# A change to a kernel

A Trainium2 kernel in raw Bass. Each change is traced through the code before it is run; then its result is given, and at the end why.

## The inputs

From the reference program:

~~~python
kernel_name = 'mk_decoder_preln_d1_seqx_r8_d22f24'
~~~

The reference program's inputs, by name, type and shape:

~~~text
x: float32 [16, 128, 256]
ctx_1024: float32 [16, 128, 128]
fside_BxSx2_0: float32 [16, 128, 2]
L0_attn_q_w: float32 [256, 256]
L0_attn_q_b: float32 [256]
L0_attn_k_w: float32 [16, 256]
L0_attn_k_b: float32 [16]
L0_attn_v_w: float32 [16, 256]
L0_attn_v_b: float32 [16]
L0_attn_o_w: float32 [256, 256]
L0_attn_o_b: float32 [256]
L0_xattn_Wq: float32 [256, 256]
L0_xattn_Wkv: float32 [128, 512]
L0_xattn_Wout: float32 [256, 256]
L0_xattn_bout: float32 [256]
L0_ffn_router_w: float32 [16, 256]
L0_ffn_w_gate: float32 [16, 256, 176]
L0_ffn_w_up: float32 [16, 256, 176]
L0_ffn_w_down: float32 [16, 176, 256]
L0_ffn_sh_gate: float32 [256, 704]
L0_ffn_sh_up: float32 [256, 704]
L0_ffn_sh_down: float32 [704, 256]
L0_ffn_sh_gate_w: float32 [256, 1]
~~~

## The kernel

This version passes the check below. Parts that the changes do not touch are left out, as marked.

~~~python
from contextlib import ExitStack
import concourse.bass as bass
from concourse import mybir
F32 = mybir.dt.float32
F32R = mybir.dt.float32r
BF16 = mybir.dt.bfloat16
ALU = mybir.AluOpType
ACT = mybir.ActivationFunctionType
AX = mybir.AxisListType
P = 128
NB = 16
D = 256
KC = D // P
# ... lines 14 to 22 left out
VW = 32
# ... lines 24 to 27 left out
TOK = NB * P
TT = 512
NT = TOK // TT
CA, CB = 5, 6
CG = CA + CB
UG = CG * NT
NG = 2
NU = NG * UG + CB * NT
RAW = CB * P
# ... lines 37 to 42 left out
def need(eng, sem, value):
    if isinstance(value, int) and value <= 0:
        return
    eng.wait_ge(sem, value)
def valid(j, c, n):
    return not isinstance(j, int) or 0 <= 4 * j + c < n
def cap(value, most):
    return min(value, most) if isinstance(value, int) else value
def steps(eng, step, first, enter, looped, last):
    for c in range(first, enter):
        step(0, c)
    with eng.Fori(0, looped) as j:
# ... lines 55 to 58 left out
def prepare(nc, io, g, tmp):
    def sb(name, shape, dt=F32):
        return tmp.enter_context(nc.sbuf_tensor(name, shape, dt))
    def sem(name):
        return tmp.enter_context(nc.semaphore(name))
    qo_nat = sb("qo_nat", [P, 2, KC, D])
    kvr_nat = sb("kvr_nat", [NE + 1, 3, D])
    bias_row = sb("bias_row", [1, D + 96])
    qb_dh = sb("qb_dh", [1, D])
    one = sb("one", [1, 1])
    wq_nat = sb("wq_nat", [P, KC, D])
# ... lines 70 to 73 left out
    x, s1, mid, acc = g["x"], g["s1"], g["mid"], g["acc"]
    ident, nident, identb = g["ident"], g["nident"], g["identb"]
# ... lines 76 to 80 left out
    with nc.Block() as block:
        @block.sync
        def _(sp):
# ... lines 84 to 91 left out
            sp.dma_start(g["ob"][:, 0, :], io["o_b"].rearrange("(a n) -> a n", a=1).partition_broadcast(P)).then_inc(ob_in, 16)
            sp.dma_start(g["ob"][:, 1, :], io["bout"].rearrange("(a n) -> a n", a=1).partition_broadcast(P)).then_inc(ob_in, 16)
            sp.wait_ge(ob_in, 32)
        @block.scalar
        def _(act):
            act.wait_ge(rows_zero, 1)
            act.dma_start(bias_row[:, 0:D], io["q_b"].rearrange("(a n) -> a n", a=1)).then_inc(row_in, 16)
            for r in range(3):
                act.dma_start(bias_row[:, D + 32 * r:D + 32 * r + HD_A], io["k_b"].rearrange("(a n) -> a n", a=1)).then_inc(row_in, 16)
# ... lines 101 to 110 left out
        def _(pool):
            nc.gpsimd.memset(bias_row[:], 0.0).then_inc(rows_zero, 1)
            nc.gpsimd.memset(ident[:], 0.0).then_inc(cleared, 1)
# ... lines 114 to 117 left out
            for t, v in ((ident, 1.0), (nident, -1.0)):
# ... lines 119 to 125 left out
            nc.gpsimd.tensor_copy(identb[:], ident[:]).then_inc(built, 1)
# ... lines 127 to 132 left out
        def _(dve):
# ... lines 134 to 138 left out
            parts = ident[:].rearrange("p (g w) -> p g w", g=4)
            nc.vector.tensor_copy(gather, parts[:, :, 0:HD_B + 1])
            nc.vector.tensor_reduce(g["of_head"][:], ident[:].rearrange("p (r i) -> p i r", i=4), AX.X, ALU.add)
            dve.wait_ge(row_in, 80)
            nc.vector.tensor_copy(qb_dh[:].rearrange("p (d h) -> p h d", h=UH), bias_row[:, 0:D].rearrange("p (h d) -> p h d", d=HD_A)).then_inc(turned_row, 1)
# ... lines 144 to 149 left out
            nc.vector.tensor_scalar(af[:, 1, :], af[:, 0, :], 3.141592653589793 / 2, None, ALU.add).then_inc(turned, 1)
            dve.wait_ge(turned, 3)
            nc.vector.tensor_scalar(turns[:], af, 1 / (2 * 3.141592653589793), ROUND, ALU.mult, ALU.add).then_inc(turned, 1)
# ... lines 153 to 155 left out
            a1, t1 = (v.rearrange("p s b f -> p (s b f)") if v is not turns else v for v in (ang[:], turns))
            tf = turns[:].rearrange("p s n -> p (s n)")
            nc.vector.scalar_tensor_tensor(a1, tf, -TWO_PI_HI, a1, ALU.mult, ALU.add).then_inc(turned, 1)
            dve.wait_ge(turned, 6)
            nc.vector.scalar_tensor_tensor(a1, tf, -TWO_PI_LO, a1, ALU.mult, ALU.add).then_inc(consts, 1)
# ... lines 161 to 170 left out
            for k in range(KC):
                for r in range(2):
                    nc.vector.tensor_copy(g["wqT"][:, k, :].rearrange("p (d h) -> p h d", h=UH)[:, 8 * r:8 * r + 8, :],
                                          s1[:, 0, P * (2 * k + r):P * (2 * k + r) + P].rearrange("p (h d) -> p h d", d=HD_A)).then_inc(wT_out, 1)
            dve.wait_ge(wT_done, 2)
            nc.vector.tensor_copy(g["woT"][:].rearrange("p k n -> p (k n)"), s1[:, 1, :]).then_inc(wT_out, 1)
# ... lines 177 to 186 left out
        def _(pe):
            pe.wait_ge(built, 2)
            pe.wait_ge(w_in, 96)
            for i in range(2):
                for k in range(KC):
                    for r in range(2):
                        last = nc.tensor.transpose(s1[:, i, P * (2 * k + r):P * (2 * k + r) + P], qo_nat[:, i, r, P * k:P * k + P], ident[:])
                last.then_inc(wT_done, 1)
            for w in range(3):
                for k in range(KC):
                    n = NE + 1 if w == 2 else UH
                    last = nc.tensor.transpose(mid[:, 64 * w + 32 * k:64 * w + 32 * k + n], kvr_nat[0:n, w, P * k:P * k + P], ident[0:n, 0:n])
# ... lines 199 to 204 left out
            nc.tensor.matmul(acc[0:96, 2:3], bias_row[:, D:D + 96], one[:], start=True, stop=True).then_inc(wT_done, 1)
def self_attention(nc, g, tmp):
    def sb(name, shape, dt=F32):
        return tmp.enter_context(nc.sbuf_tensor(name, shape, dt))
    def sem(name):
        return tmp.enter_context(nc.semaphore(name))
    x, s1, s2, mid, acc = g["x"], g["s1"], g["s2"], g["mid"], g["acc"]
# ... lines 212 to 217 left out
    xn = sb("xn", [P, 2, D])
# ... lines 219 to 229 left out
    o = sb("o", [P, 2, D])
# ... lines 231 to 233 left out
    (init, ln_stats, ln_aggr, eps_done, rstd_done, xn_done, trx_done, xnT_done, proj_done, qkv_out, q_hi, q_split,
     k_hi, ks_done, ob_added, s1_done, max_done, mx_hi, mx_split, mT_done, mT_out, s2_done, exp_done, pv_done, sums_out, tb_done, rc_done,
     o_normed, trO_done, oT_done, out_done, x_added) = (sem("a_" + n) for n in (
        "init", "ln_stats", "ln_aggr", "eps_done", "rstd_done", "xn_done", "trx_done", "xnT_done", "proj_done", "qkv_out",
        "q_hi", "q_split", "k_hi", "ks_done", "ob_added", "s1_done", "max_done", "mx_hi", "mx_split", "mT_done", "mT_out",
        "s2_done", "exp_done", "pv_done", "sums_out", "tb_done", "rc_done", "o_normed", "trO_done", "oT_done", "out_done", "x_added"))
    AHEAD = 4
# ... lines 241 to 243 left out
    def tables(c):
        return (2 * (c + AHEAD), 2 * (c + AHEAD) + 1) if -AHEAD <= c < 0 else ()
    def at(j, c):
        return 4 * j + c, c % SLOTS, j + c // SLOTS
    with nc.Block() as block:
        @block.sync
        def _(sp):
            def step(j, c):
                if valid(j, c + 3, NB):
# ... lines 253 to 255 left out
                    for row, part in ((0, qhi), (32, qhi), (64, qlo)):
                        for k in range(KC):
                            sp.dma_start(qs[row + 8 * k:row + 8 * k + 8, s].bitcast(F32),
# ... lines 259 to 265 left out
        def _(pool):
            nc.gpsimd.memset(v[:], 1.0).then_inc(init, 1)
            def step(j, c):
                if valid(j, c + 3, NB):
# ... lines 270 to 272 left out
                    if not (isinstance(b, int) and b < 2):
                        _, s_2, r_2 = at(j, c + 1)
                        pool.wait_ge(stack_in[s_2], 16 * STACK_DMAS * (r_2 + 1))
                    nc.gpsimd.tensor_tensor(qhi[:, p].rearrange("p k t -> p (k t)"), qf[:, p].rearrange("p k t -> p (k t)"), g["zero"][:, 0:1].broadcast_to([P, D]), ALU.add).then_inc(q_hi, 1)
# ... lines 277 to 279 left out
                    if isinstance(b, int) and b == 0:
                        pool.wait_ge(init, 2)
                    nc.gpsimd.tensor_tensor(ks[0:96, s], kf[:, p], g["zero"][0:96, 0:1].broadcast_to([96, P]), ALU.add).then_inc(k_hi, 1)
                if valid(j, c + AHEAD, NB):
                    b, s, r = at(j, c + AHEAD)
                    pool.wait_ge(xn_done, b + 1)
                    nc.gpsimd.tensor_tensor(x[:, b, :], x[:, b, :], g["ob"][:, 0, :], ALU.add).then_inc(ob_added, 1)
                if valid(j, c + LN_AHEAD, NB):
                    b, s, r = at(j, c + LN_AHEAD)
                    pool.wait_ge(ln_aggr, b + 1)
                    nc.gpsimd.tensor_tensor(rstd[:, s, 0:1], mv[:, s, 1:2], g["ln_eps"][:, 0:1], ALU.add).then_inc(eps_done, 1)
# ... lines 291 to 294 left out
        def _(dve):
            nc.vector.memset(ks[:].bitcast(F32), 1.0).then_inc(init, 1)
            def step(j, c):
                moments, ahead, split, p1, done = (valid(j, c + d, NB) for d in (LN_AHEAD, AHEAD, 3, 2, -1))
                bm, sm, _ = at(j, c + LN_AHEAD)
                b, s, r = at(j, c + AHEAD)
                b1, sl1, _ = at(j, c + 2)
                b0, sl0, _ = at(j, c - 1)
                done = done and not (isinstance(b0, int) and b0 < 0)
                def row_max(n):
                    if p1:
# ... lines 306 to 308 left out
                        nc.vector.tensor_reduce(mx[:, 4 * n:4 * n + 4], s1[:, n % 2, :].rearrange("p (h k) -> p h k", h=4),
# ... lines 310 to 322 left out
                if moments:
                    if isinstance(bm, int) and bm in (0, 4):
# ... lines 325 to 344 left out
                if done:
                    dve.wait_ge(out_done, b0 + 1)
                    dve.wait_ge(ob_added, b0 + 1)
                    nc.vector.tensor_tensor(x[:, b0, :], mid[:, 0:D], x[:, b0, :], ALU.add).then_inc(x_added, 1)
# ... lines 349 to 357 left out
        def _(act):
            def step(j, c):
                def exps(u):
                    if valid(j, c, NB):
                        b, s, _ = at(j, c)
                        act.wait_ge(s2_done, 2 * b + u + 1)
                        need(act, pv_done, 2 * b + u - 1)
                        nc.scalar.activation(pt[:, u].rearrange("p h q -> p (h q)"), s2[:, u].rearrange("p a n -> p (a n)"),
                                             ACT.Exp, scale=HD_A ** -0.5).then_inc(exp_done, 1)
                if valid(j, c - 1, NB):
                    b, s, _ = at(j, c - 1)
                    act.wait_ge(pv_done, 2 * b + 2)
# ... lines 370 to 372 left out
                if valid(j, c - 1, NB):
                    b, s, _ = at(j, c - 1)
                    act.wait_ge(trO_done, b + 1)
                    nc.scalar.copy(oT[:, s % 2].rearrange("p k t -> p (k t)"), mid[:, 0:D]).then_inc(oT_done, 1)
                if valid(j, c + 1, NB):
                    b, s, _ = at(j, c + 1)
                    act.wait_ge(mT_done, b + 1)
                    if not (isinstance(b, int) and b < 2):
# ... lines 381 to 384 left out
                if valid(j, c + AHEAD, NB):
                    b, s, _ = at(j, c + AHEAD)
                    p = s % 2
                    act.wait_ge(trx_done, b + 1)
                    nc.scalar.copy(xnT[:, p].rearrange("p k t -> p (k t)"), mid[:, 0:D]).then_inc(xnT_done, 1)
                    act.wait_ge(proj_done, b + 1)
                    need(act, q_split, b - 1)
                    need(act, ks_done, b - 1)
                    if isinstance(b, int) and b == 0:
                        act.wait_ge(init, 2)
# ... lines 395 to 400 stand in the diff
                    nc.scalar.copy(rope[:, n // 4, 4 * (n % 4):4 * (n % 4) + 4, :].rearrange("p b t -> p (b t)"),
                                   s2[:, n % 2, 0, :]).then_inc(tab_out, 1)
            steps(act, step, -LN_AHEAD, 1, 2, NB)
        @block.tensor
        def _(pe):
            def step(j, c):
                b1, sl1, r1 = at(j, c + 2)
                b2, sl2, r2 = at(j, c)
                b0, sl0, _ = at(j, c - 1)
                b3, sl3, _ = at(j, c + AHEAD)
                ahead, p1, pm, p2, done = (valid(j, c + d, NB) for d in (AHEAD, 2, 1, 0, -1))
                def scores(n):
# ... lines 413 to 418 left out
                    nc.tensor.matmul(s1[:, n % 2, :], g["identb"][:], g["mask_q"][:], start=True, stop=False)
                    for h in range(4):
                        last = nc.tensor.matmul(s1[:, n % 2, P * h:P * h + P], qs[0:MROW, sl1, 4 * n + h, :], ks[0:MROW, sl1, :],
                                                start=False, stop=(h == 3))
                    last.then_inc(s1_done, 1)
                def shifted(u):
                    if not p2:
                        return
                    if u == 0:
                        pe.wait_ge(mrow_in[sl2], 16 * (r2 + 1))
                        if isinstance(b2, int) and b2 == 0:
                            pe.wait_ge(tab_out, 8)
                    need(pe, exp_done, 2 * b2 + u - 1)
                    for q in range(2):
                        nc.tensor.matmul(s2[:, u, q, :], g["identb"][:], g["mask_k"][:], start=True, stop=False)
                        last = nc.tensor.matmul(s2[:, u, q, :], ks[:, sl2, :], qs[:, sl2, 8 * u + 4 * q:8 * u + 4 * q + 4, :],
                                                start=False, stop=True)
                    last.then_inc(s2_done, 1)
                def values(u):
                    if not p2:
                        return
                    pe.wait_ge(exp_done, 2 * b2 + u + 1)
                    if u == 0:
                        need(pe, o_normed, b2)
                        pe.wait_ge(mT_out, cap(b2 + 2, NB))
                    for q in range(2):
                        row = VW * (2 * u + q)
                        last = nc.tensor.matmul(acc[row:row + VW, :], v[:, sl2, :], pt[:, u, 4 * q:4 * q + 4, :], start=True, stop=True)
                    last.then_inc(pv_done, 1)
                def turn_x():
                    if ahead:
                        pe.wait_ge(xn_done, b3 + 1)
                        need(pe, qkv_out, b3)
                        need(pe, x_added, b3 - AHEAD)
                        for k in range(KC):
                            last = nc.tensor.transpose(mid[:, P * k:P * k + P], xn[:, sl3 % 2, P * k:P * k + P], g["ident"][:])
                        last.then_inc(trx_done, 1)
                    for n in tables(c):
                        pe.wait_ge(widened, 2 * n + 2)
                        need(pe, tab_out, n - 1)
                        for q in range(4):
                            last = nc.tensor.transpose(s2[:, n % 2, 0, P * q:P * q + P], wide[:, n % 2, q, :], g["ident"][:])
# ... lines 461 to 478 left out
                if done:
                    pe.wait_ge(sums_out, b0 + 1)
                    for i in range(4):
                        last = nc.tensor.transpose(acc[:, P * i:P * i + P], sums[:, P * i:P * i + P], g["ident"][:])
# ... lines 483 to 485 left out
                if done:
                    pe.wait_ge(o_normed, b0 + 1)
                    pe.wait_ge(qkv_out, cap(b0 + AHEAD + 1, NB))
                    for k in range(KC):
                        last = nc.tensor.transpose(mid[:, P * k:P * k + P], o[:, sl0 % 2, P * k:P * k + P], g["ident"][:])
                    last.then_inc(trO_done, 1)
                if pm:
                    pe.wait_ge(mx_split, b2 + 2)
                    need(pe, o_normed, b2)
                    if isinstance(b2, int) and b2 <= 0:
                        need(pe, mT_out, b2 + 1)
                    nc.tensor.matmul(acc[0:32, 384:512], mxs[:, (sl2 + 1) % 2].rearrange("p a h -> p (a h)"), g["nident"][:],
                                     start=True, stop=True).then_inc(mT_done, 1)
                shifted(1)
                if done:
                    pe.wait_ge(oT_done, b0 + 1)
                    for k in range(KC):
                        last = nc.tensor.matmul(mid[:, 0:D], oT[:, sl0 % 2, k, :], g["woT"][:, k, :], start=(k == 0), stop=(k == KC - 1))
                    last.then_inc(out_done, 1)
                values(0)
# ... lines 506 to 514 stand in the diff
        return tmp.enter_context(nc.sbuf_tensor(name, shape, dt))
    def sem(name):
        return tmp.enter_context(nc.semaphore(name))
    x, s1, s2, mid, acc = g["x"], g["s1"], g["s2"], g["mid"], g["acc"]
    NUNIT = 2 * NB
    QK = 4 * P
    kst, of_head = g["kst"], g["of_head"]
    qst = sb("b_qst", [MROW, SLOTS, 4, P], F32R)
    q_spread = sb("b_q_spread", [MROW + 2, 2, UH, P], F32R)
# ... lines 524 to 528 left out
    xn = sb("b_xn", [P, 2, D])
# ... lines 530 to 542 left out
    o = sb("b_o", [P, 2, D])
# ... lines 544 to 548 left out
    (init, ln_stats, ln_aggr, eps_done, rstd_done, xn_done, trx_done, xcT_done, qk_done, qk_swapped, qk_out, sin_done,
     turned, qk_hi, qk_lo, ob_added, v_done, v_out, s1_done, max_done, mx_hi, mx_split, mT_done, mT_out, s2_done, exp_done,
     q_spread_a, q_spread_p, k_spread_p, k_spread_v, sums_out, tb_done, pv_done, rc_done, o_normed, trO_done, oT_done, out_done, x_added) = (sem("b_s_" + n) for n in (
        "init", "ln_stats", "ln_aggr", "eps_done", "rstd_done", "xn_done", "trx_done", "xcT_done", "qk_done", "qk_swapped",
        "qk_out", "sin_done", "turned", "qk_hi", "qk_lo", "ob_added", "v_done", "v_out", "s1_done", "max_done", "mx_hi",
        "mx_split", "mT_done", "mT_out", "s2_done", "exp_done", "q_spread_a", "q_spread_p", "k_spread_p", "k_spread_v", "sums_out", "tb_done", "pv_done", "rc_done", "o_normed", "trO_done", "oT_done",
# ... lines 555 to 564 left out
    def k_spread_half(eng, ops, j, c, u, done):
# ... lines 566 to 568 left out
        eng.wait_ge(k_in[s], 16 * TERMS * (r + 1))
        need(eng, s1_done, 4 * b - 4)
# ... lines 571 to 573 left out
    with nc.Block() as block:
# ... lines 575 to 604 left out
        def _(pool):
            nc.gpsimd.memset(v[:], 1.0).then_inc(init, 1)
            def step(j, c):
# ... lines 608 to 626 left out
                if c % 2 and has(j, c + LN_AHEAD):
                    b, p = batch(j, c + LN_AHEAD)
                    pool.wait_ge(ln_aggr, b + 1)
                    nc.gpsimd.tensor_tensor(rstd[:, p, 0:1], mv[:, p, 1:2], g["ln_eps"][:, 0:1], ALU.add).then_inc(eps_done, 1)
# ... lines 631 to 633 left out
                    nc.gpsimd.tensor_tensor(x[:, b, :], x[:, b, :], g["ob"][:, 1, :], ALU.add).then_inc(ob_added, 1)
            steps(pool, step, FIRST, ENTER, LOOPED, LAST)
        @block.vector
        def _(dve):
            def step(j, c):
# ... lines 639 to 641 left out
                def row_max(n):
                    if p1:
# ... lines 644 to 646 left out
                        nc.vector.tensor_reduce(mx[:, 4 * n:4 * n + 4], s1[:, n % 2, :].rearrange("p (h k) -> p h k", h=4),
# ... lines 648 to 661 left out
                if not even and has(j, c + TURN_AHEAD):
# ... lines 663 to 665 left out
                    nc.vector.tensor_tensor(by_cos[:], by_cos[:], by_sin[:], ALU.add).then_inc(turned, 1)
# ... lines 667 to 676 left out
                if not even and has(j, c - 3) and has(j, c - 2):
# ... lines 678 to 680 left out
                    nc.vector.tensor_tensor(x[:, b0, :], mid[:, 0:D], x[:, b0, :], ALU.add).then_inc(x_added, 1)
# ... lines 682 to 701 left out
        def _(act):
            def step(j, c):
                even = c % 2 == 0
                def exps(u):
                    if has(j, c):
                        b, s, _ = at(j, c)
                        act.wait_ge(s2_done, 2 * b + u + 1)
                        need(act, pv_done, 2 * b + u - 1)
                        nc.scalar.activation(pt[:, u].rearrange("p h q -> p (h q)"), s2[:, u].rearrange("p a n -> p (a n)"),
# ... lines 711 to 722 left out
                if has(j, c - 1):
                    b, s, _ = at(j, c - 1)
                    act.wait_ge(pv_done, 2 * b + 2)
                    need(act, tb_done, b)
                    nc.scalar.copy(sums[:], acc[:]).then_inc(sums_out, 1)
                if even and has(j, c + V_AHEAD):
                    b, p = batch(j, c + V_AHEAD)
                    act.wait_ge(v_done, b + 1)
                    if isinstance(b, int) and b == 0:
                        act.wait_ge(init, 1)
                    nc.scalar.copy(v[:, p, :, 0:HD_B], mid[:, 0:D].rearrange("p (h d) -> p h d", h=NH_B)).then_inc(v_out, 1)
# ... lines 734 to 736 left out
                if not even and has(j, c - 3) and has(j, c - 2):
                    b, p = batch(j, c - 3)
                    act.wait_ge(trO_done, b + 1)
                    nc.scalar.copy(oT[:, p].rearrange("p k t -> p (k t)"), mid[:, 0:D]).then_inc(oT_done, 1)
                if not even and has(j, c + TURN_AHEAD):
                    b, p = batch(j, c + TURN_AHEAD)
                    act.wait_ge(turned, b + 1)
                    if not (isinstance(b, int) and b < 2):
# ... lines 745 to 753 left out
                if has(j, c + 1):
                    b, s, _ = at(j, c + 1)
                    act.wait_ge(mT_done, b + 1)
                    if not (isinstance(b, int) and b < 2):
# ... lines 758 to 770 left out
        def _(pe):
            def step(j, c):
# ... lines 773 to 778 left out
                def scores(n):
# ... lines 780 to 787 left out
                    nc.tensor.matmul(s1[:, n % 2, :], qst[:, sl1, n, :], k_spread[:, sl1 % 2, 4 * n:4 * n + 4, :],
                                     start=True, stop=True).then_inc(s1_done, 1)
                def shifted(u):
# ... lines 791 to 798 left out
                    for q in range(2):
                        last = nc.tensor.matmul(s2[:, u, q, :], kst[:, sl2, 2 * u + q, :], q_spread[:, sl2 % 2, 8 * u + 4 * q:8 * u + 4 * q + 4, :],
                                                start=True, stop=True)
                    last.then_inc(s2_done, 1)
                def values(u, d):
                    if not has(j, c + d):
                        return
                    b, _, _ = at(j, c + d)
                    half = (c + d) % 2
                    bt, par = batch(j, c + d - half)
                    pe.wait_ge(exp_done, 2 * b + u + 1)
                    if u == 0:
                        need(pe, o_normed, b)
                        pe.wait_ge(mT_out, cap(b + 2, NUNIT))
                        if half == 0:
                            pe.wait_ge(v_out, bt + 1)
                    for h in range(8):
                        row, col = VW * (2 * u + h // 4), P * (h % 4)
                        head = UH * half + 4 * (h % 4) + 2 * u + h // 4
                        last = nc.tensor.matmul(acc[row:row + VW, col:col + P], v[:, par, head, :], pt[:, u, h, :],
                                                start=True, stop=True)
                    last.then_inc(pv_done, 1)
                scores(0)
                values(1, -1)
                if not odd and has(j, c + V_AHEAD):
# ... lines 824 to 826 left out
                    nc.tensor.matmul(mid[:, 0:D], xcT[:, p, KC, :], g["wkv"][:, D:2 * D], start=True, stop=True).then_inc(v_done, 1)
# ... lines 828 to 835 left out
                if not odd and has(j, c + PROJ_AHEAD):
# ... lines 837 to 841 left out
                    for k in range(KC):
                        nc.tensor.transpose(mid[:, P * k:P * k + P], xn[:, p, P * k:P * k + P], g["ident"][:])
                    nc.tensor.transpose(mid[:, 2 * P:3 * P], ctx[:, p, :], g["ident"][:]).then_inc(trx_done, 1)
                scores(2)
                if odd and has(j, c - 3) and has(j, c - 2):
# ... lines 847 to 850 left out
                    for k in range(KC):
                        last = nc.tensor.transpose(mid[:, P * k:P * k + P], o[:, p, P * k:P * k + P], g["ident"][:])
                    last.then_inc(trO_done, 1)
                shifted(1)
                if has(j, c + 1):
                    pe.wait_ge(mx_split, b2 + 2)
                    need(pe, o_normed, b2)
                    if isinstance(b2, int) and b2 <= 0:
# ... lines 859 to 862 left out
                if odd and has(j, c - 3) and has(j, c - 2):
                    b, p = batch(j, c - 3)
                    pe.wait_ge(oT_done, b + 1)
                    for k in range(KC):
                        last = nc.tensor.matmul(mid[:, 0:D], oT[:, p, k, :], g["wout"][:, k, :], start=(k == 0), stop=(k == KC - 1))
# ... lines 868 to 877 left out
                values(0, 0)
            steps(pe, step, FIRST, ENTER, LOOPED, LAST)
def unit(j, c):
    if c >= UG:
        j, c = j + 1, c - UG
    if isinstance(j, int) and j == NG:
        t, q = divmod(c, CB)
        rows = LASTC if q == CB - 1 else P
        return NG, c, t, q, CG * NG + q, rows, q == 0, q == CB - 1
    if c < CA * NT:
        t, q = divmod(c, CA)
        return j, c, t, q, CG * j + q, P, q == 0, q == CA - 1
    t, q = divmod(c - CA * NT, CB)
    return j, c, t, CB + q, CG * j + CA + q, P, q == 0, q == CB - 1
def mixture(nc, io, g, out, tmp):
    def sb(name, shape, dt=F32):
        return tmp.enter_context(nc.sbuf_tensor(name, shape, dt))
    def sem(name):
        return tmp.enter_context(nc.semaphore(name))
    x, ident, s1, s2, last2 = g["x"], g["ident"], g["s1"], g["s2"], g["last2"]
    NSLOT = 2 * CB
# ... lines 899 to 901 left out
    ROWS = NE + NSH
    stored_weights = nc.dram_tensor("token_weights", [ROWS, TOK], F32, kind="Internal").ap()
    combT = sb("combT", [ROWS, 2, TT])
    per_row = sb("per_row", [P, 4, TT])
    wgu = sb("wgu", [P, NSLOT, 2, KC, 2, P], F32R)
    wd = sb("wd", [P, NSLOT, 2, D], F32R)
    raw_gu = sb("raw_gu", [P, 2, KC, RAW])
    raw_d = sb("raw_d", [P, CB, D])
    logits_ps, yT = last2[:, 1, :], last2
    raw_in, w_hi, w_lo = sem("raw_in"), sem("w_hi"), sem("w_lo")
    weights_stored = [sem(f"weights_stored{i}") for i in range(2)]
    wide_in = [sem(f"wide_in{i}") for i in range(4)]
# ... lines 914 to 916 left out
    (gate_done, up_done, silu_done, prod_done, h_done, h_hi, h_lo, down_done, y_added) = (sem("u_" + n) for n in (
        "gate_done", "up_done", "silu_done", "prod_done", "h_done", "h_hi", "h_lo", "down_done", "y_added"))
    yt_done, x_final, stored = sem("yt_done"), sem("x_final"), sem("stored")
    comb_ready, raw_tail = sem("comb_ready"), sem("raw_tail")
    GROUP_DMAS = 9
    FREE = 4
    BT = TT // P
    NR = NB // BT
# ... lines 925 to 933 left out
    sg = sb("silu_gate", [P, 2, TT])
    prod = sb("prod", [P, TT])
    h = sb("h_full", [P, 2, TT])
    xn = h[:].rearrange("p a (i d) -> p (a i) d", d=D)
    xf = sg
    lgT = prod
    hhi = sb("h_hi", [P, 4, TT], F32R)
    hlo = sb("h_lo", [P, 4, TT], F32R)
    def mix_steps(eng, step, last):
        for c in range(2):
            step(0, c)
        with eng.Fori(0, NG) as j:
            for c in range(2, UG + 2):
                step(j, c)
        for c in range(NG * UG + 2, last + 1):
            step(c // UG, c % UG) if c < (NG + 1) * UG else step(NG, c - NG * UG)
    def exists(j, c):
        return not isinstance(j, int) or 0 <= UG * j + c < NU
    def back(j, c, n):
        c -= n
        return (j, c) if c >= 0 else (j - 1, c + UG)
    def pieces(j, c):
        slot, rows = unit(j, c)[3], unit(j, c)[5]
        start = P * (slot if slot < CB else CA + slot - CB)
        found, row = [], 0
        while row < rows:
            e = (start + row) // FE
            end = min(rows, FE * (e + 1) - start)
            found.append((row, end, e))
            row = end
        return found
    def wide_loads(j, c):
        if c >= UG:
            j, c = j + 1, c - UG
# ... lines 968 to 973 stand in the diff
        if 3 <= c <= 18 and c % 3 == 0:
            return CB + c // 3 - 1, c // 3 - 1, P
        if c >= 24 and c % 4 == 0 and c // 4 - 6 < CA:
            return c // 4 - 6, c // 4 - 6, P
        return None
    def split_count(j, c):
        if isinstance(j, int) and j == NG:
            return CG * NG + CB - 1
        return CG * j + (CA + c // 3 - 1 if c <= 18 else CG + c // 4 - 6)
    def raw_wait(eng, j, c):
        if isinstance(j, int) and j == NG:
            eng.wait_ge(raw_tail, 16)
        else:
            eng.wait_ge(raw_in, 16 * GROUP_DMAS * (2 * j + (2 if c <= 18 else 3)))
    with nc.Block() as block:
        @block.sync
        def _(sp):
            down = io["w_down"].rearrange("e i n -> (e i) n")
            def columns(e, n, lo, first, width):
                for w, name in enumerate(("w_gate", "w_up")):
                    for k in range(KC):
                        sp.dma_start(raw_gu[:, w, k, lo:lo + n * width].rearrange("p (e i) -> p e i", e=n),
                                     io[name][e:e + n, P * k:P * k + P, first:first + width].rearrange("e p i -> p e i")).then_inc(raw_in, 16)
            def store_weights():
                for n in range(NT):
                    sp.wait_ge(comb_out, n + 1)
                    sp.dma_start(stored_weights[:, TT * n:TT * n + TT], combT[:, n % 2, :]).then_inc(weights_stored[n % 2], 16)
            for j in range(NG):
                need(sp, w_lo, CG * j)
                cut = CA * P - 3 * FE
                columns(8 * j, 3, 0, 0, FE)
                columns(8 * j + 3, 1, 3 * FE, 0, cut)
                row = CG * P * j
# ... lines 1007 to 1012 stand in the diff
                row += CA * P
                sp.dma_start(raw_d[:, 0:CB, :], down[row:row + CB * P, :].rearrange("(c p) n -> p c n", p=P)).then_inc(raw_in, 16)
            sp.wait_ge(w_lo, CG * NG)
            for w, name in enumerate(("sh_gate", "sh_up")):
                for k in range(KC):
                    for half in range(2):
                        cols = slice(2 * FE * half, 2 * FE * (half + 1))
                        sp.dma_start(raw_gu[:, w, k, cols], io[name][P * k:P * k + P, cols]).then_inc(raw_in, 16)
# ... lines 1021 to 1027 stand in the diff
        def _(pool):
            def split_lo(slot, raw, rows, n):
                pool.wait_ge(w_hi, n + 1)
                nc.gpsimd.tensor_tensor(wgu[:, slot, :, :, 1, 0:rows].rearrange("p w k n -> p (w k) n"),
                                        raw_gu[:, :, :, P * raw:P * raw + rows].rearrange("p w k n -> p (w k) n"),
                                        wgu[:, slot, :, :, 0, 0:rows].rearrange("p w k n -> p (w k) n").bitcast(F32), ALU.subtract)
                nc.gpsimd.tensor_tensor(wd[0:rows, slot, 1, :], raw_d[0:rows, raw, :],
                                        wd[0:rows, slot, 0, :].bitcast(F32), ALU.subtract).then_inc(w_lo, 1)
            for n in range(NR):
                four = slice(BT * n, BT * n + BT)
                pool.wait_ge(ln_aggr, BT * n + BT)
# ... lines 1039 to 1047 stand in the diff
                if exists(j, c):
                    rows = unit(j, c)[5]
                    pool.wait_ge(h_hi, u + 1)
                    pool.wait_ge(down_done, u - 3 + FREE)
                    nc.gpsimd.tensor_tensor(hlo[0:rows, c % 4, :], h[0:rows, c % 2, :], hhi[0:rows, c % 4, :].bitcast(F32),
                                            ALU.subtract).then_inc(h_lo, 1)
                at = split_at(j, c)
                if at:
                    split_lo(*at, split_count(j, c))
            mix_steps(pool, step, NU - 1)
        @block.scalar
        def _(act):
            def split_hi(slot, raw, rows, n):
                nc.scalar.copy(wgu[:, slot, :, :, 0, 0:rows].rearrange("p w k n -> p (w k) n"),
                               raw_gu[:, :, :, P * raw:P * raw + rows].rearrange("p w k n -> p (w k) n"))
                nc.scalar.copy(wd[0:rows, slot, 0, :], raw_d[0:rows, raw, :]).then_inc(w_hi, 1)
            def logits_out(n):
                act.wait_ge(lgT_done, n + 1)
                need(act, logit_done, n)
                nc.scalar.copy(lgT[0:NE + 1, :], s2[0:NE + 1, 0, 0, :]).then_inc(lgT_out, 1)
            for n in range(NR):
                if n:
                    act.wait_ge(lgT_done, n)
                    act.wait_ge(x_lo, n)
                for a in range(2):
                    act.wait_ge(trx_done, 2 * n + a + 1)
# ... lines 1074 to 1082 stand in the diff
                                 ACT.Exp, scale=-1.0).then_inc(r_exp, 1)
            for q in range(1, CA):
                split_hi(q, q, P, q)
            for n in range(4):
# ... lines 1087 to 1103 stand in the diff
                    rows = unit(j, c)[5]
                    act.wait_ge(gate_done, u + 1)
                    need(act, prod_done, u - 1)
                    nc.scalar.activation(sg[0:rows, c % 2, :], s1[0:rows, c % 2, :], ACT.Silu).then_inc(silu_done, 1)
                jb, cb = back(j, c, 1)
                if exists(jb, cb):
                    rows = unit(jb, cb)[5]
# ... lines 1111 to 1117 stand in the diff
                    act.wait_ge(down_done, FREE + UG * j + (0 if c <= 18 else CA * NT))
                    split_hi(*at, None)
            mix_steps(act, step, NU)
        @block.vector
        def _(dve):
            nc.vector.memset(pr[:, :, NE:NE + 4], -1.0).then_inc(r_dve, 1)
            def moments(n):
                for b in range(BT * n, BT * n + BT):
                    nc.vector.bn_stats(stats[:, b, :], x[:, b, :]).then_inc(ln_stats, 1)
                dve.wait_ge(ln_stats, BT * n + BT)
                for b in range(BT * n, BT * n + BT):
                    nc.vector.bn_aggr(mv[:, b, :], stats[:, b, :]).then_inc(ln_aggr, 1)
            def normalised(n):
                dve.wait_ge(rstd_done, n + 1)
                need(dve, trx_done, 2 * n)
                for i in range(BT):
                    b = BT * n + i
                    last = nc.vector.tensor_scalar(xn[:, i, :], x[:, b, :], mv[:, b, 0:1], rstd[:, 1, b:b + 1], ALU.subtract, ALU.mult)
                last.then_inc(xn_done, 1)
            def lo_parts(n):
                dve.wait_ge(x_hi, 2 * n + 2)
                nc.vector.tensor_tensor(xlo[:, :, TT * n:TT * n + TT], xf[:], xhi[:, :, TT * n:TT * n + TT].bitcast(F32),
# ... lines 1140 to 1160 left out
            then(nc.vector.tensor_reduce(red[:, 1, :], pr[:, :, 0:NE], AX.X, ALU.add))
# ... lines 1162 to 1168 left out
                last = nc.vector.match_replace(out=rest[:, b, :], in_to_replace=top[:, b, :], in_values=pr[:, b, :], imm_value=0.0)
            then(last)
            then(nc.vector.tensor_tensor(comb[:, :, 0:NE], pr[:, :, 0:NE], rest[:, :, 0:NE], ALU.subtract))
            then(nc.vector.tensor_reduce(red[:, 2, :], comb[:, :, 0:NE], AX.X, ALU.add))
            then(nc.vector.tensor_scalar(red[:, 2, :], red[:, 2, :], 1e-9, None, ALU.max))
            then(nc.vector.reciprocal(red[:, 2, :], red[:, 2, :]))
            then(nc.vector.tensor_tensor(comb[:, :, 0:NE], comb[:, :, 0:NE], wide(red[:, 2, :]), ALU.mult))
            dve.wait_ge(r_exp, 2)
# ... lines 1177 to 1182 stand in the diff
                    rows = unit(j, c)[5]
                    need(dve, h_done, u)
                    dve.wait_ge(silu_done, u + 1)
                    dve.wait_ge(up_done, u + 1)
                    nc.vector.tensor_tensor(prod[0:rows, :], s2[0:rows, c % 2, 0, :], sg[0:rows, c % 2, :], ALU.mult).then_inc(prod_done, 1)
                    dve.wait_ge(prod_done, u + 1)
                    need(dve, h_lo, u - 1)
                    dve.wait_ge(wide_in[c % 4], 16 * wide_loads(j, c))
                    nc.vector.tensor_tensor(h[0:rows, c % 2, :], per_row[0:rows, c % 4, :], prod[0:rows, :], ALU.mult).then_inc(h_done, 1)
                jb, cb = back(j, c, 2)
                if exists(jb, cb) and unit(jb, cb)[7]:
# ... lines 1194 to 1203 stand in the diff
            return 2 * NT * j + (c // CA if c < CA * NT else NT + (c - CA * NT) // CB)
        @block.tensor
        def _(pe):
            def transposes(n):
                pe.wait_ge(xn_done, n + 1)
                need(pe, x_hi, 2 * n)
                for a in range(2):
                    for i in range(2):
                        for k in range(KC):
                            last = nc.tensor.transpose(s1[:, a, D * i + P * k:D * i + P * k + P], xn[:, 2 * a + i, P * k:P * k + P], ident[:])
                    last.then_inc(trx_done, 1)
            transposes(0)
            for n in range(NR):
                pe.wait_ge(x_full, 2 * n + 2)
                for k in range(KC):
                    last = nc.tensor.matmul(s2[0:NE + 1, 0, 0, :], g["wr"][:, k, :], xf[:, k, :], start=(k == 0), stop=(k == KC - 1))
# ... lines 1220 to 1223 left out
                for i in range(BT):
                    col = (NE + 1) * (BT * n + i)
                    last = nc.tensor.transpose(logits_ps[:, col:col + NE + 1], lgT[0:NE + 1, P * i:P * i + P], ident[0:NE + 1, 0:NE + 1])
                last.then_inc(logit_done, 1)
            def comb_transposes():
                pe.wait_ge(comb_ready, 1)
                for n in range(4):
                    need(pe, comb_out, n - 1)
                    for q in range(4):
                        last = nc.tensor.transpose(s2[0:ROWS, n % 2, 1, P * q:P * q + P], comb[:, 4 * n + q, :], ident[:])
                    last.then_inc(comb_trans, 1)
            pe.wait_ge(x_lo, NR)
            pe.wait_ge(x_hi, NB // 2)
            def three(ps, w_hi_ap, w_lo_ap, m_hi, m_lo, start, stop):
# ... lines 1238 to 1243 stand in the diff
                    gj, gc, t, slot, chunk, rows, first, last_of = unit(j, c)
                    pe.wait_ge(w_lo, chunk + 1)
                    toks = slice(TT * t, TT * t + TT)
                    need(pe, silu_done, u - 1)
                    for w, ps, done in ((0, s1[0:rows, c % 2, :], gate_done), (1, s2[0:rows, c % 2, 0, :], up_done)):
                        if w == 1:
                            need(pe, prod_done, u - 1)
                        for k in range(KC):
# ... lines 1252 to 1254 left out
                    if isinstance(u, int) and u == 0:
                        comb_transposes()
                jb, cb = back(j, c, 2)
                if exists(jb, cb):
                    gj, gc, t, slot, chunk, rows, first, last_of = unit(jb, cb)
                    if first:
                        pe.wait_ge(y_added, tiles(gj, gc) + 1)
                    pe.wait_ge(h_lo, u - 1)
                    r = cb % 4
                    for m in range(2):
# ... lines 1265 to 1278 stand in the diff
            return ctx.enter_context(nc.sbuf_tensor(name, shape, dt))
        g = {
            "x": sb("x_sb", [P, NB, D]),
            "ident": sb("ident", [P, P]), "nident": sb("nident", [P, P]), "identb": sb("identb", [P, P], BF16),
            "ln_eps": sb("ln_eps", [P, 4]), "ln_pow": sb("ln_pow", [P, 4]), "ones_row": sb("ones_row", [1, P]), "zero": sb("zero", [P, 4]),
            "wr": sb("wr", [P, KC, NE + 1]),
            "s1": ctx.enter_context(nc.psum_tensor("s1", [P, 2, 512], F32)),
            "s2": ctx.enter_context(nc.psum_tensor("s2", [P, 2, 2, 512], F32)),
            "x_in": [ctx.enter_context(nc.semaphore(n)) for n in ("first_x_in", "rest_x_in")],
        }
        last2 = ctx.enter_context(nc.psum_tensor("last2", [P, 2, 512], F32))
        g["last2"], g["mid"], g["acc"] = last2, last2[:, 0, :], last2[:, 1, :]
        with ExitStack() as att:
            def sa(name, shape, dt=F32):
                return att.enter_context(nc.sbuf_tensor(name, shape, dt))
            g.update({
                "ob": sa("ob", [P, 2, D]), "vb_row": sa("vb_row", [1, HD_A]),
                "wqT": sa("wqT", [P, KC, D]), "woT": sa("woT", [P, KC, D]), "wkT": sa("wkT", [P, KC, 96]),
                "wvT": sa("wvT", [P, KC, HD_A]), "qkb": sa("qkb", [P, 3]),
                "wqB": sa("wqB", [P, KC, 2, P]), "wkB": sa("wkB", [P, 2, P]), "wkv": sa("wkv", [P, 2 * D]),
                "wout": sa("wout", [P, KC, D]), "rope": sa("rope", [P, 2, NB, P]),
# ... lines 1300 to 1334 left out
~~~

## The check

Each version is built for the chip and then run in the instruction-level simulator with its race detector on. The run must end, and the outputs must be finite and agree with the reference within bounds. A version can fail by a data race, a semaphore race, a deadlock, NaN or inf, wrong values, a read of memory that it has not written, or a refusal by the build. The simulator fills memory that was never written with NaN and refuses most reads of bytes that still belong to an earlier tile.

## Change 1, to the kernel above

~~~diff
--- before.py
+++ after.py
@@ -395,6 +395,7 @@
                     for k in range(KC):
                         nc.scalar.activation(qf[:, p, k, :], mid[:, P * k:P * k + P], ACT.Identity, bias=g["qkb"][:, k:k + 1])
                     nc.scalar.activation(kf[:, p, :], mid[0:96, 256:384], ACT.Identity, bias=g["qkb"][0:96, 2:3])
+                    need(act, pv_done, 2 * (b - AHEAD) + 2)
                     nc.scalar.copy(v[:, s, 0:HD_A], mid[:, 384:400]).then_inc(qkv_out, 1)
                 for n in tables(c):
                     act.wait_ge(tab_done, n + 1)
@@ -506,9 +507,9 @@
                 if c != -2:
                     turn_x()
                 scores(3)
-                values(1)
                 if c != -2:
                     project()
+                values(1)
             steps(pe, step, -LN_AHEAD, 1, 2, NB)
 def cross_attention(nc, io, g, tmp):
     def sb(name, shape, dt=F32):
@@ -968,6 +969,18 @@
         def loads(g, last):
             return sum(len(pieces(g, i)) for i in range(c % 4, last + 1, 4))
         return loads(0, UG - 1) * j + loads(j if isinstance(j, int) else 0, c)
+    def spread_weights(eng, j, c):
+        if exists(j, c):
+            t = unit(j, c)[2]
+            for first, last, e in pieces(j, c):
+                row = e + 8 * (j + 1 if c >= UG else j)
+                eng.dma_start(per_row[first:last, c % 4, :],
+                              stored_weights[bass.ds(row, 1), TT * t:TT * t + TT].partition_broadcast(last - first)).then_inc(wide_in[c % 4], 16)
+    def final_tile(j, c):
+        if not (isinstance(j, int) and j == NG):
+            return None
+        t, over = divmod(c - (CB + 3), CB)
+        return t if over == 0 and 0 <= t < NT - 1 else None
     def split_at(j, c):
         if isinstance(j, int) and j == NG:
             return (CB - 1, CB - 1, LASTC) if c == 2 else None
@@ -1007,6 +1020,10 @@
                 sp.dma_start(raw_d[:, 0:CA, :], down[row:row + CA * P, :].rearrange("(c p) n -> p c n", p=P)).then_inc(raw_in, 16)
                 if j == 0:
                     store_weights()
+                    for i in range(2):
+                        sp.wait_ge(weights_stored[i], 32)
+                    for c in range(4):
+                        spread_weights(sp, 0, c)
                 sp.wait_ge(w_lo, CG * j + CA)
                 columns(8 * j + 3, 1, 0, cut, FE - cut)
                 columns(8 * j + 4, 4, FE - cut, 0, FE)
@@ -1021,7 +1038,7 @@
             sp.dma_start(raw_d[:, 0:CA, :], io["sh_down"][0:CA * P, :].rearrange("(c p) n -> p c n", p=P)).then_inc(raw_in, 16)
             sp.dma_start(raw_d[0:LASTC, CA, :], io["sh_down"][CA * P:NSH * FE, :]).then_inc(raw_tail, 16)
             for n in range(4):
-                sp.wait_ge(x_final, 4 * n + 4)
+                sp.wait_ge(x_final, 2 * n + 2)
                 sp.dma_start(out[4 * n:4 * n + 4].rearrange("b p d -> p b d"), x[:, 4 * n:4 * n + 4, :]).then_inc(stored, 16)
             sp.wait_ge(stored, 64)
         @block.gpsimd
@@ -1039,9 +1056,10 @@
                 nc.gpsimd.tensor_tensor(rstd[:, 0, four], mv[:, four, 1], g["ln_eps"][:, 0:1].broadcast_to([P, BT]), ALU.add).then_inc(eps_done, 1)
                 pool.wait_ge(eps_done, n + 1)
                 nc.gpsimd.tensor_tensor(rstd[:, 1, four], rstd[:, 0, four], g["ln_pow"][:, 0:1].broadcast_to([P, BT]), ALU.pow).then_inc(rstd_done, 1)
+            split_lo(0, 0, P, 0)
             nc.gpsimd.memset(y[:, 0], 0.0).then_inc(down_done, FREE)
             nc.gpsimd.memset(y[:, 1], 0.0).then_inc(y_added, 1)
-            for q in range(CA):
+            for q in range(1, CA):
                 split_lo(q, q, P, q)
             def step(j, c):
                 u = UG * j + c
@@ -1074,9 +1092,10 @@
                     src = s1[:, a, :].rearrange("p (i k t) -> p i k t", i=2, k=KC)
                     nc.scalar.copy(xf[:, :, 2 * P * a:2 * P * a + 2 * P].rearrange("p k (i t) -> p i k t", i=2), src).then_inc(x_full, 1)
                     nc.scalar.copy(xhi[:, :, TT * n + 2 * P * a:TT * n + 2 * P * a + 2 * P].rearrange("p k (i t) -> p i k t", i=2), src).then_inc(x_hi, 1)
+                if n == 1:
+                    act.wait_ge(raw_in, 16 * GROUP_DMAS)
+                    split_hi(0, 0, P, 0)
                 logits_out(n)
-            act.wait_ge(raw_in, 16 * GROUP_DMAS)
-            split_hi(0, 0, P, 0)
             act.wait_ge(r_dve, 2)
             nc.scalar.activation(pr[:, :, 0:NE], lg[:], ACT.Exp).then_inc(r_exp, 1)
             nc.scalar.activation(comb[:, :, NE], logits_ps[:, 0:NB * (NE + 1)].rearrange("p (b e) -> p b e", b=NB)[:, :, NE],
@@ -1087,17 +1106,6 @@
                 act.wait_ge(comb_trans, n + 1)
                 need(act, weights_stored[n % 2], 16 * (n // 2))
                 nc.scalar.copy(combT[:, n % 2, :], s2[0:ROWS, n % 2, 1, :]).then_inc(comb_out, 1)
-            def spread_weights(j, c):
-                if exists(j, c):
-                    t = unit(j, c)[2]
-                    for first, last, e in pieces(j, c):
-                        row = e + 8 * (j + 1 if c >= UG else j)
-                        act.dma_start(per_row[first:last, c % 4, :],
-                                      stored_weights[bass.ds(row, 1), TT * t:TT * t + TT].partition_broadcast(last - first)).then_inc(wide_in[c % 4], 16)
-            act.wait_ge(weights_stored[0], 32)
-            act.wait_ge(weights_stored[1], 32)
-            for c in range(3):
-                spread_weights(0, c)
             def step(j, c):
                 u = UG * j + c
                 if exists(j, c):
@@ -1111,7 +1119,8 @@
                     act.wait_ge(h_done, u)
                     act.wait_ge(down_done, u - 4 + FREE)
                     nc.scalar.copy(hhi[0:rows, cb % 4, :], h[0:rows, cb % 2, :]).then_inc(h_hi, 1)
-                spread_weights(j, c + 3)
+                if not isinstance(j, int) or UG * j + c > 0:
+                    spread_weights(act, j, c + 3)
                 at = split_at(j, c)
                 if at:
                     raw_wait(act, j, c)
@@ -1177,6 +1186,12 @@
             then(nc.vector.tensor_scalar(red[:, 3, :], comb[:, :, NE], 1.0, None, ALU.add))
             then(nc.vector.reciprocal(red[:, 3, :], red[:, 3, :]))
             nc.vector.tensor_copy(comb[:, :, NE:NE + NSH], red[:, 3, :].unsqueeze(2).broadcast_to([P, NB, NSH])).then_inc(comb_ready, 1)
+            def final_add(t):
+                for a in range(2):
+                    b = BT * t + 2 * a
+                    dve.wait_ge(yt_done, 2 * t + a + 1)
+                    nc.vector.tensor_tensor(x[:, b:b + 2, :].rearrange("p b d -> p (b d)"), s2[:, a, 1, :],
+                                            x[:, b:b + 2, :].rearrange("p b d -> p (b d)"), ALU.add).then_inc(x_final, 1)
             def step(j, c):
                 u = UG * j + c
                 if exists(j, c):
@@ -1194,10 +1209,10 @@
                     gj, gc, t = unit(jb, cb)[0:3]
                     dve.wait_ge(down_done, UG * jb + cb + 1 + FREE)
                     nc.vector.tensor_tensor(y[:, :, TT * t:TT * t + TT], last2[:], y[:, :, TT * t:TT * t + TT], ALU.add).then_inc(y_added, 1)
+                if final_tile(j, c) is not None:
+                    final_add(final_tile(j, c))
             mix_steps(dve, step, NU + 1)
-            for b in range(NB):
-                dve.wait_ge(yt_done, b + 1)
-                nc.vector.tensor_tensor(x[:, b, :], s1[:, b % 2, 0:D], x[:, b, :], ALU.add).then_inc(x_final, 1)
+            final_add(NT - 1)
         def tiles(j, c):
             if isinstance(j, int) and j == NG:
                 return 2 * NT * NG + c // CB
@@ -1238,6 +1253,14 @@
                 nc.tensor.matmul(ps, w_hi_ap, m_hi, start=start, stop=False)
                 nc.tensor.matmul(ps, w_hi_ap, m_lo, start=False, stop=False)
                 return nc.tensor.matmul(ps, w_lo_ap, m_hi, start=False, stop=stop)
+            def final_transposes(t):
+                pe.wait_ge(y_added, 2 * NT * NG + t + 2)
+                need(pe, x_final, 2 * t)
+                for a in range(2):
+                    for i in range(2):
+                        for m in range(2):
+                            last = nc.tensor.transpose(s2[:, a, 1, D * i + P * m:D * i + P * m + P], y[:, m, P * (BT * t + 2 * a + i):P * (BT * t + 2 * a + i) + P], ident[:])
+                    last.then_inc(yt_done, 1)
             def step(j, c):
                 u = UG * j + c
                 if exists(j, c):
@@ -1265,14 +1288,10 @@
                         last = three(last2[:, m, :], wd[0:rows, slot, 0, P * m:P * m + P], wd[0:rows, slot, 1, P * m:P * m + P],
                                      hhi[0:rows, r, :], hlo[0:rows, r, :], first, last_of)
                     last.then_inc(down_done, 1)
+                if final_tile(j, c) is not None:
+                    final_transposes(final_tile(j, c))
             mix_steps(pe, step, NU + 1)
-            pe.wait_ge(silu_done, NU)
-            for b in range(NB):
-                pe.wait_ge(y_added, (2 * NG + 1) * NT + 1)
-                need(pe, x_final, b - 1)
-                for m in range(2):
-                    last = nc.tensor.transpose(s1[:, b % 2, P * m:P * m + P], y[:, m, P * b:P * b + P], ident[:])
-                last.then_inc(yt_done, 1)
+            final_transposes(NT - 1)
 def build(nc, io, out):
     with ExitStack() as ctx:
         def sb(name, shape, dt=F32):
~~~

### Trace

1. Hunks in order.
 - Attention ScalarE: `need(act, pv_done, 2 * (b - AHEAD) + 2)` before the copy into `v[:, s]`.
 - Attention PE: `values(1)` moves behind `project()`; banks `acc` and `mid`.
 - `spread_weights` takes an engine; `final_tile` is new.
 - SP waits on `weights_stored` and spreads c = 0..3 into `per_row`, `wide_in`.
 - Output waits become `2 * n + 2`.
 - Pool: `split_lo(0, ...)` moves before the `y` memsets.
 - ScalarE: `split_hi(0, ...)` moves into n == 1; its two `weights_stored` waits for 32 and its spreads of c = 0..3 go.
 - VectorE and PE: the final transposes and adds go by tile, through `s2[:, a, 1, :]`, partly inside the steps; `pe.wait_ge(silu_done, NU)` goes.

2. Is `v` overwritten before its last reader? `at` gives slot c % SLOTS and round j + c // SLOTS with index 4j + c, so SLOTS is 4, and batch b shares its slot with b - 4. `values(1)` of b - 4 now follows `project()` of b in one PE step, so `proj_done` no longer covers that read. The new wait does: b = 4 needs 2, the two `pv_done` increments of batch 0; b = 10 needs 14; b = 15 needs 24, batch 11. For b = 0..3 the value is at most 0 and `need` skips it, with no previous reader. In `Fori`, b is 4j + c + 4 with c at least 1, so the value is positive.

3. Can that wait form a cycle? PE's `values(1)` waits only for `exp_done` 2b + 2. On ScalarE everything after the AHEAD block is printed and holds no `exps` call, and the left-out lines of the step body lie before that block, so both calls stand ahead of the new wait. `shifted(1)`, which feeds `exps(1)`, precedes `project()`. The later PE wait `qkv_out >= b0 + AHEAD + 1` in step b2 names batch b2 + 3, whose copy needs `values(1)` of step b2 - 1, already issued. No cycle.

4. Does anything else lean on the old place? `pt` reuse waits for `pv_done`, and the `sums` copy waits for `pv_done` 2b + 2. The projection results sit in `mid` and the values in `acc`, different banks of `last2`. Closed.

5. First weights chunk. ScalarE at n == 1 waits for `raw_in` 144: 4 + 4 column DMAs and one `raw_d` make 9, issued by SP with `need(sp, w_lo, 0)` skipped. `w_hi` becomes 1, Pool's `split_lo(0)` passes, `w_lo` becomes 1. Pool has finished all four rstd rounds before it blocks, so VectorE's normalisation is not starved. ScalarE and Pool then do 1..4 in the same order, so the counts agree.

6. Can PE step 0 now start too soon? It first waits for `x_lo` NR and `x_hi` 8, which covers the router's reads of `s1`. Each router round transposes `lgT`, whose contents ScalarE copies from `s2[..., 0, 0, :]`; the wait line itself is left out. Each `logit_done` round consumes that copy, and `comb_ready` is not needed for step 0's gate and up banks. `last2` is written only at step 2, behind `h_lo` 1, which depends on step 0's combined weights.

7. The `y` memsets are later: can PE's first down matmul outrun them? At step 2, cb = 0 is `first`, and `tiles` + 1 = 1 makes PE wait for `y_added` 1, the second memset. ScalarE's wait for `down_done` 1 at u = 1 can therefore only be met by the memset's increment of FREE, not by PE. VectorE's add waits for `down_done` of its chunk. Ordered.

8. Does ScalarE read `stored_weights` without ordering? Its first spread is in step (0, 1), for c = 4. Before it in that step stands `act.wait_ge(h_done, u)` with u = 1. `h_done` 1 follows VectorE's wait on `wide_in[0]`, filled by DMAs that SP issues after both `weights_stored` reach 32. With two stores per semaphore, 32 is the complete count. The DMA page of the Trainium skill says that the full completion increment means the data has landed, so the chain holds.

9. `per_row` and `wide_in`. SP loads c = 0, 1, 2, 3; `UG*j + c > 0` suppresses only the duplicate c = 3. c = 4 goes to slot 0 after `h_done` 1, so VectorE has read the slot and its wait on c = 0's total has passed; c = 7 goes to slot 3 at step 4 after `h_done` 4. Across groups UG = 44 is a multiple of 4. `wide_loads` counts the same pieces. SP's waits need `comb_out` 4, which needs only PE step 0 and ScalarE's prologue, neither of which needs the second raw group.

10. Final tiles. NU = 88 + 24 = 112, and the tail runs j = 2, c = 2..25. `final_tile` gives t = 0, 1, 2 at c = 9, 15, 21; t = 3 comes after the steps. Tile t ends at chunk 6t + 5; VectorE adds it at step 6t + 7, making `y_added` 1 + 16 + t + 1 = 18 + t, exactly `2 * NT * NG + t + 2`. For t = 3 the add is at c = 25 and the count is 21. PE waits at step 6t + 9 for something VectorE does at 6t + 7, so nothing circles.

11. Banks. `s2[:, a, 1, :]` is 512 fp32, one bank by the PSUM page of the Trainium skill. Up matmuls use index 0 of that axis, another bank. The earlier user, the comb transposes, was read by ScalarE before its steps. Is reuse guarded? For t = 1 PE needs `x_final` 2, both adds of tile 0; t = 3 needs 6. `s1` is no longer touched at the end, so the dropped `silu_done` wait guards nothing.

12. Indices and counts. Transposes cover batch 4t + 2a + i at columns D*i + P*m; the add takes `x[:, b:b + 2, :]` with b = 4t + 2a: 512 against 512, t = 3, a = 1 ending at batch 15. `yt_done` reaches 2t + a + 1 before each add, and only one input is PSUM. Output n waits for 2n + 2, both adds of tile n; n = 3 waits for 8. VectorE writes later `y` tiles in other columns than PE reads.

13. Weighing: every moved access keeps an ordering edge. The riskiest is ScalarE's spread without its own `weights_stored` wait, closed by `act.wait_ge(h_done, u)` before it; next is the `v` overwrite, closed by the new `pv_done` wait. A hidden alias of `wgu` in left-out lines cannot be judged. The forecast is a pass.

Verdict before the run: it passes the check (chance of passing: 88 in 100).

### Result

The version passed the check.

## Why change 1 passed

A near version failed with a data race:

~~~text
RaceCondition: Single-core race (core 0)
WRITE(v) without proper synchronization with prior op READ(v) which is PE instruction #178, but this WRITE is only synchronized with PE instructions through #176.
Prior Instruction I-1638 :  PE Matmult out=[dt.float32@last2_set+98816:[[1024, 32], [1, 512]]] in=[dt.float32@pt_set+1536:[[2048, 128], [1, 512]], dt.float32@v_set:[[128, 128], [1, 32]]] start_tensor_calc=True stop_tensor_calc=True tile_size=(128, 32) tile_position=(0, 96)  update:S[a_pv_done]++1
Current Instruction I-1137 : ACT TensorCopy out=[dt.float32@v_set:[[128, 128], [1, 16]]] in=[dt.float32@last2_set+384:[[1024, 128], [1, 16]]]  update:S[a_qkv_out]++1
~~~

From that version to this one:

~~~diff
--- before.py
+++ after.py
@@ -396,4 +396,5 @@
                         nc.scalar.activation(qf[:, p, k, :], mid[:, P * k:P * k + P], ACT.Identity, bias=g["qkb"][:, k:k + 1])
                     nc.scalar.activation(kf[:, p, :], mid[0:96, 256:384], ACT.Identity, bias=g["qkb"][0:96, 2:3])
+                    need(act, pv_done, 2 * (b - AHEAD) + 2)
                     nc.scalar.copy(v[:, s, 0:HD_A], mid[:, 384:400]).then_inc(qkv_out, 1)
                 for n in tables(c):
~~~

`at` gives slot `c % SLOTS`, and the message's row of 128 elements of `v` is four slots of 32, so batch b overwrites the slot of batch b - 4. In a PE step, `values(1)` of b - 4 used to stand before `project()` of b. ScalarE's `act.wait_ge(proj_done, b + 1)` therefore also covered that read. The change puts `values(1)` last, and `proj_done` then says nothing about it.

The added `need(act, pv_done, 2 * (b - AHEAD) + 2)` restores the edge: `values(1)` of b - 4 makes the increment that reaches this count (b = 4 needs 2, b = 15 needs 24).

The near version lacks only that line. Its message names the pair: PE instruction #178, a matmul at tile position (0, 96) reading `v` and incrementing `a_pv_done` (u = 1, q = 1 in `values`), against the ScalarE copy into `v` that increments `a_qkv_out`. ScalarE was synchronised only through #176, likely the last projection matmul. The rule, from the message, is that a write needs an ordering edge from the other engine's earlier read of the same bytes.

No cycle arises: `values(1)` waits for `exp_done`, and its producer stands earlier in ScalarE's step.

On a chip. No chip run of this version is shown, and a pass in the simulator leaves that open.

The trace in hindsight. The forecast was right. Step 2 decided it, and the near version's message confirms it: without the `pv_done` wait the read and write of `v` race.
Step 6 says "`last2` is written only at step 2": the router's transposes write `logits_ps`, which is `last2[:, 1, :]`, before the steps, and later steps write it too.
Step 9 says `comb_out` 4 "needs only PE step 0 and ScalarE's prologue": it also needs VectorE's `comb_ready` and Pool's first `w_lo`.
Neither changes the conclusion. Step 6 leans on a left-out wait for the `lgT` copy, steps 2 and 3 on the left-out body of `project()` and `steps`. The pass settles for the simulator the doubts on the `weights_stored` chain and the final tiles.

To carry over. When a consumer is moved behind another instruction on its engine, check which waits elsewhere covered it only through that instruction's semaphore, and whether a wait on the consumer's own semaphore, with the count of the right earlier batch, replaces them.
